# A change to a kernel

A Trainium2 kernel in raw Bass. Each change is traced through the code before it is run; then its result is given, and at the end why.

## The inputs

From the reference program:

~~~python
kernel_name = 'mk_conv_attn_hybrid_d2_conv_nchw384_r2_3d1904'
~~~

The reference program's inputs, by name, type and shape:

~~~text
x: float32 [16, 192, 32, 32]
L0_conv_ln_g: float32 [192, 32, 32]
L0_conv_ln_b: float32 [192, 32, 32]
L0_conv_wq_p: float32 [8, 24, 24]
L0_conv_bq_p: float32 [8, 24]
L0_conv_wq_d: float32 [192, 1, 3, 3]
L0_conv_bq_d: float32 [192]
L0_conv_wk_p: float32 [8, 24, 24]
L0_conv_bk_p: float32 [8, 24]
L0_conv_wk_d: float32 [192, 1, 3, 3]
L0_conv_bk_d: float32 [192]
L0_conv_wv_p: float32 [8, 24, 24]
L0_conv_bv_p: float32 [8, 24]
L0_conv_wv_d: float32 [192, 1, 3, 3]
L0_conv_bv_d: float32 [192]
L0_conv_alpha: float32 [8]
L0_conv_w_f: float32 [192, 192]
L0_conv_b_f: float32 [192]
L1_attn_W_qkv: float32 [576, 192]
L1_attn_W_proj: float32 [192, 192]
L1_attn_b_proj: float32 [192]
L1_ffn_gate_w: float32 [192, 4]
L1_ffn_gate_b: float32 [4]
L1_ffn_w1: float32 [4, 192, 768]
L1_ffn_b1: float32 [4, 768]
L1_ffn_w2: float32 [4, 768, 192]
L1_ffn_b2: float32 [4, 192]
~~~

## The kernel

This version passes the check below. Parts that the changes do not touch are left out, as marked.

~~~python
from contextlib import ExitStack
import concourse.bass as bass
from concourse import mybir
F32 = mybir.dt.float32
F32R = mybir.dt.float32r
BF16 = mybir.dt.bfloat16
I32 = mybir.dt.int32
U32 = mybir.dt.uint32
ALU = mybir.AluOpType
ACT = mybir.ActivationFunctionType
AX = mybir.AxisListType.X
NEG = -3.0e38
P = 128
BANK = 512
def hybrid_block_kernel(nc, x, ln_g, ln_b, conv_w, conv_bias_row, conv_taps, conv_bias, alpha_rows, w_f_t, b_f,
                        w_qkv_a, w_qkv_b, w_proj, w_proj_t, b_proj, gate_w_a, gate_w_b, gate_b, w1_a, w1_b, b1_t,
                        w2, b2, out):
    B, C, SH, SW = x.shape
# ... lines 19 to 25 left out
    XP = 1160
    SL = SH * PW
    TAPS = [3 * dy + dx for dy in range(3) for dx in range(3)]
    SHIFT = [PW * dy + dx for dy in range(3) for dx in range(3)]
    STACKS = [TAPS[:5], TAPS[5:]]
    KROWS = [(HC + 1) * len(s) for s in STACKS]
    H, D = 6, C // 6
    PAIR_GROUPS = 3
    SCALE = float(D) ** -0.5
    E = gate_w_a.shape[1]
    HID = w1_a.shape[1] // E
    J = HID // P
    CB = C - P
    CE = C + E
    QC = N // BANK
    TPC = BANK // P
    PAIRS = NH // 2
    W = 32
    ROUNDS = [(kind, n) for f in range(2) for kind, n in (("pair", 2 * f), ("pair", 2 * f + 1), ("values", f))]
    NR = len(ROUNDS)
    assert (N, C, CB, QC, HC * NH) == (1024, 192, 64, 2, C) and KROWS[0] <= P
# ... lines 47 to 52 stand in the diff
    EARLY = 5
    FRONT = EARLY + E
    FRONT_COL = NBLK + 1
    TABLE = FRONT_COL + 2 * FRONT
    scratch = nc.dram_tensor("padded_scratch", [C, XP], F32, kind="Internal").ap()
    inside_taps = nc.dram_tensor("inside_taps", [len(TAPS), SL], F32, kind="Internal").ap()
    routed = nc.dram_tensor("routed_rows", [NBLK * BANK, C], F32, kind="Internal").ap()
    answers = nc.dram_tensor("expert_rows", [NBLK * BANK, C], F32, kind="Internal").ap()
    zero_rows = nc.dram_tensor("zero_rows", [BANK, C], F32, kind="Internal").ap()
    tokens = nc.dram_tensor("token_rows", [B, P, NC, C], F32, kind="Internal").ap()
    with ExitStack() as ctx:
        base = (nc.sbuf_base + 31) // 32 * 32
        place = [0]
        def at(name, shape, dt, offset):
            return nc.alloc_sbuf_tensor_at(name, shape, dt, offset=base + offset)
        def size(shape, dt):
            n = 1
            for s in shape[1:]:
                n *= s
            return (n * (2 if dt == BF16 else 4) + 31) // 32 * 32
        def sb(name, shape, dt=F32):
            t = at(name, shape, dt, place[0])
            place[0] += size(shape, dt)
            return t
        def sb_split(name, shape):
            hi = sb(name + "_hi", shape, F32R)
            src = at(name + "_src", shape, F32, place[0])
# ... lines 80 to 88 left out
        assert 2 * PAIRS * RING + 2 * 4 * 2 * N <= place[0]
# ... lines 90 to 92 left out
        U = place[0]
# ... lines 94 to 97 left out
        assert TAB + size([1, TABLE], I32) <= place[0]
# ... lines 99 to 116 left out
        earlier = sb("earlier", [P, P])
        ones128 = sb("ones128", [P, P])
        before = sb("before", [P, E, E])
# ... lines 120 to 142 left out
        xn = at("xn", [HALF, 2, N], F32, place[0])
        v_sb = at("v_sb", [P, NC, C], F32, place[0])
        norm_sb = at("norm_sb", [P, 2 * P], F32, place[0] + 4 * NC * C)
        aT = at("aT", [P, 2 * P], F32, place[0] + 4 * NC * C + 4 * 2 * P)
        place[0] += 4 * 2 * N
        book_at = place[0]
        xpad = sb("xpad", [HALF, 2, XP])
        TP = slice(HALF, HALF + 1)
# ... lines 151 to 162 left out
        assert booked[0] <= place[0]
        R_T = place[0]
# ... lines 165 to 169 left out
        R = place[0]
        K = 1024
        QS = at("QS", [P, 2, H, BANK], F32R, R)
        qkt = at("qkt", [P, NC, PAIRS, P], F32, R)
        xhat = [at(f"xhat{j}", [P, TPC, 2 * P], F32, R + (68, 12)[j] * K) for j in range(2)]
        xhat2_at = [at("xhat2_0", [P, NC, C], F32, R + 16 * K)]
        routed_at = [R + 48 * K]
# ... lines 177 to 186 left out
        assert routed_at[0] <= R + 52 * K
        attn_t = at("attn_t", [2 * W, 2, P], F32, R + 22 * K)
        KS = at("KS", [P, H, N], F32R, R + 24 * K)
        qk_pair = [at(f"qk_pair{s}", [P, N], F32, R_T + 4 * K * s) for s in range(2)]
        QKh = at("QKh", [P, 3, N], F32R, R + 48 * K)
        QKl = at("QKl", [P, 3, N], F32R, R + 60 * K)
        vp = at("vp", [P, 2, N], F32, R + 54 * K)
        PT = [at(f"PT{h}", [P, NC, P], F32, R + (48 + 4 * h) * K) for h in range(H)]
        A_END = R + 72 * K
        assert base + A_END <= nc.sbuf_usable_end, (base + A_END, nc.sbuf_usable_end)
        wp_src = [at(f"wp_src{i}", [P, C], F32, R + 65 * K + 768 * i) for i in range(4)]
        bp_src = at("bp_src", [P, 2], F32, R + 69 * K)
        bp_row = at("bp_row", [P, 2, P], F32, R + 70 * K)
        bpb = at("bpb", [P, C], F32, R + 71 * K)
        wtap = [at(f"wtap{s}", [P, NH, CM], F32, R + 54 * K + 3 * K * s) for s in range(2)]
        mask_wide = at("mask_wide", [P, P], F32, R + 68 * K)
        inside = at("inside", [1, XP], F32, R + 60 * K)
        gw_bc = at("gate_w_bc", [P, C, E], F32, R + 51 * K)
        gtmp = at("gate_products", [P, E, C], F32, R_T + 8 * K)
        zeros = at("zeros", [P, TPC * C], F32, R + 48 * K)
        place[0] = TAB + size([1, TABLE], I32)
        bcur = [sb(f"bcur{n}", [P, BL]) for n in range(2)]
        cur = [sb(f"cur{n}", [P, 4 * W1L], F32R) for n in range(2)]
        assert place[0] <= book_end
        place[0] = book_end
        xgt = [sb(f"xgt{n}", [P, TPC, 2 * P]) for n in range(3)]
        X0 = [sb(f"X0_hi{n}", [P, BANK], F32R) for n in range(2)]
        X1 = [sb(f"X1_{n}", [P, BANK], F32R) for n in range(2)]
# ... lines 215 to 232 stand in the diff
            return ps[:, b * BANK:(b + n) * BANK]
        def sem(name):
            return ctx.enter_context(nc.semaphore(name))
        def sems(text):
            return map(sem, text.split())
        conv_ps, qkT_ps, logit_ps, attnT_ps, mix_ps, y_ps = sems("conv_ps qkT_ps logit_ps attnT_ps mix_ps y_ps")
        lnT_ps, qk_ps, v_ps, s_ps, pT_ps, pv_ps, norm_ps, o_ps, stat_ps, count_ps = sems(
            "lnT_ps qk_ps v_ps s_ps pT_ps pv_ps norm_ps o_ps stat_ps count_ps")
        conv_sb, e_sb, mix_sb, T_hi, qk_hi, v_done, exp_sb, PT_act, norm_cp, gexp_sb = sems(
            "conv_sb e_sb mix_sb T_hi qk_hi v_done exp_sb PT_act norm_cp gexp_sb")
        chain, qkT_sb, qkT_sb2, lm_sb, attn_sb, attnT_sb, y_sb, veps, xhat_sb, T_lo, qk_lo, mx_sb, PT_dve, linv_sb, at_sb, o_sb = sems(
            "chain qkT_sb qkT_sb2 lm_sb attn_sb attnT_sb y_sb veps xhat_sb T_lo qk_lo mx_sb PT_dve linv_sb at_sb o_sb")
        xtwice_sb = sem("xtwice_sb")
        veps2, xhat2_sb, gsub, rowsum_sb, count_sb, slot_sb, table_sb = sems(
            "veps2 xhat2_sb gsub rowsum_sb count_sb slot_sb table_sb")
        xstat, img_veps, xg_sb, xn_sb, xn_flat, wide_sb, rstd_sb, rstd2_sb, tb_sb, img_rstd = sems(
            "xstat img_veps xg_sb xn_sb xn_flat wide_sb rstd_sb rstd2_sb tb_sb img_rstd")
        ring_ld = [sem(f"ring_ld{p}") for p in range(PAIRS)]
        WAVES = [(0, 2 * P), (2 * P, BANK), (BANK, N)]
        key_ld = [[sem(f"key_ld{w}_{j}") for j in range(2)] for w in range(3)]
# ... lines 253 to 255 left out
        w_ld = {k: sem("w_ld_" + k) for k in "conv small proj qkv ln mask gate zero w1a w1b w2 bias".split()}
# ... lines 257 to 261 left out
        bcur_sb, xT_ps, xT_hi, xT_lo, up_ps, gelu_sb, lo_sb, down_ps, acc_ps, y_acc, yrow_sb = sems(
            "bcur_sb xT_ps xT_hi xT_lo up_ps gelu_sb lo_sb down_ps acc_ps y_acc yrow_sb")
# ... lines 264 to 291 left out
        def load_pairs(sp, i, h):
            sp.wait_ge(scr_w[h], 16 * (i + 1))
            for p in (2 * h, 2 * h + 1):
                for s, taps in enumerate(STACKS):
                    for j, tap in enumerate(taps):
# ... lines 297 to 302 left out
        def load_keys(queue, w, j, r, part):
            cols = slice(*WAVES[w])
            queue.dma_start(KS[D * r:D * (r + 1), j:H:2, cols].bitcast(F32),
                            part[64 + D * j:64 + D * (j + 1), :, cols].bitcast(F32)).then_inc(key_ld[w][j], 16)
        def load_queries(queue, w, j, r, part):
            cols, half = slice(*WAVES[w]), WAVES[w][0] // BANK
            inside_half = slice(WAVES[w][0] - BANK * half, WAVES[w][1] - BANK * half)
            queue.dma_start(QS[D * r:D * (r + 1), half, j:H:2, inside_half].bitcast(F32),
                            part[D * j:D * (j + 1), :, cols].bitcast(F32)).then_inc(query_ld[w][j], 16)
# ... lines 312 to 348 left out
        class Passage:
            def __init__(self, with_image):
                self.pieces, self.of, self.stat = [], [[] for _ in SOFT], {}
                taken = {"act": 0, "dve": 0}
                for n, (qc, h) in enumerate(SOFT):
# ... lines 354 to 386 left out
        UNITS = [(i, c) for i in range(B) for c in range(QC)]
# ... lines 388 to 392 left out
        def weights_of(r):
            return cur_early if r % 2 and r < EARLY else cur[r % 2]
        UNIT_OF = {finish_block(u): u for u in range(len(UNITS))}
        def acc_bank(r, tt):
            return 2 + (TPC * r + tt) % 5
        def wait_down(eng, n):
            if n % J == J - 1:
                eng.wait_ge(acc_ps, 2 * (n // J + 1))
            else:
                eng.wait_ge(down_ps, (J - 1) * (n // J) + n % J + 1)
        LATE = 7
        LATE_USES = []
        for r in range(-1, NBLK):
# ... lines 406 to 409 left out
            if r in UNIT_OF:
                LATE_USES += [("out", UNIT_OF[r], 0), ("out", UNIT_OF[r], 1)]
        LATE_USES += [("out", u, part) for u in range(len(UNITS)) if finish_block(u) >= NBLK for part in range(2)]
        @block.sync
        def _(sp):
# ... lines 415 to 422 left out
            for p in range(PAIRS):
                for s, taps in enumerate(STACKS):
# ... lines 425 to 432 left out
            sp.dma_start(gw_bc[:, P:C, :], gate_w_b[0:CB, :].partition_broadcast(P)).then_inc(w_ld["gate"], 16)
# ... lines 434 to 437 left out
            sp.dma_start(ident_g[P - HALF:HALF, HALF:HALF + E], gate_w_b[0:CB, :]).then_inc(w_ld["gate"], 16)
# ... lines 439 to 445 left out
            for i in range(B):
# ... lines 447 to 458 left out
                for j in range(2):
                    for r, part in enumerate((QKh, QKh, QKl)):
                        load_keys(sp, 1, j, r, part)
                for j in range(2):
                    for r, part in enumerate((QKh, QKl, QKh)):
                        load_queries(sp, 1, j, r, part)
                sp.wait_ge(qk_lo, NQ * (i + 1))
                for j in range(2):
                    for r, part in enumerate((QKh, QKh, QKl)):
                        load_keys(sp, 2, j, r, part)
# ... lines 469 to 471 left out
                for j in range(2):
                    for r, part in enumerate((QKh, QKl, QKh)):
                        load_queries(sp, 2, j, r, part)
# ... lines 475 to 480 left out
                else:
                    for n, part in enumerate((w1_a, w1_b)):
                        sp.dma_start(w_raw[:, :, (2 * n + 1) * W1L:(2 * n + 2) * W1L],
                                     part.rearrange("p (e f) -> p e f", e=E)).then_inc(w_ld["w1" + "ab"[n]], 16)
                    for e in range(E):
                        sp.dma_start(w_raw[:, e, 4 * W1L:WL].rearrange("p (j r c) -> p j r c", r=2, c=C)[:, :, 1, :],
                                     w2[:, J * e:J * (e + 1), :]).then_inc(w_ld["w2"], 16)
                    sp.dma_start(wb_all[:, :, 0:J], b1_t.rearrange("p (e j) -> p e j", e=E)).then_inc(w_ld["bias"], 16)
                    sp.dma_start(wb_all[:, :, J:BL], b2.partition_broadcast(P)).then_inc(w_ld["bias"], 16)
# ... lines 490 to 495 left out
            def load_weights(r):
                expert = sp.value_load(tab[0:1, expert_col(r):expert_col(r) + 1], min_val=0, max_val=E - 1)
                if r >= 2:
                    sp.wait_ge(up_ps, J * (r - 1))
                sp.dma_start(weights_of(r)[:, :].bitcast(F32), w_all[:, bass.ds(expert, 1), 0:4 * W1L].rearrange("p e f -> p (e f)").bitcast(F32)
                             ).then_inc(cur_ld[r % 2], 16)
            def load_block(r):
                if r >= 3:
                    sp.wait_ge(xT_ps, 2 * (r - 2))
                rows = block_rows_of(routed, r).rearrange("(p k) c -> p k c", k=TPC)
                sp.dma_start(xgt[r % 3][:, :, 0:C], rows).then_inc(xgt_ld[r % 3], 16)
                sp.dma_start(xgt[r % 3][:, :, C:2 * P], rows[:, :, P:C]).then_inc(xgt_ld[r % 3], 16)
# ... lines 508 to 537 left out
            for r in range(NBLK):
# ... lines 539 to 543 left out
                if r + 1 in UNIT_OF:
                    load_tokens(UNIT_OF[r + 1])
                if r:
                    store_block(r - 1)
                if r - 1 in UNIT_OF:
                    store_output(UNIT_OF[r - 1])
# ... lines 550 to 565 left out
        def _(pool):
# ... lines 567 to 624 left out
            def token_rstd(i, j):
                pool.wait_ge(veps, 2 * i + j + 1)
                ch = slice(TPC * j, TPC * (j + 1))
                g.tensor_tensor(rstd[:, 1, ch], rstd[:, 0, ch], minus_half[:, 0:TPC], ALU.pow).then_inc(rstd_sb, 1)
            def token_rstd2(i, j):
                pool.wait_ge(veps2, 2 * i + j + 1)
                ch = slice(TPC * j, TPC * (j + 1))
# ... lines 632 to 647 left out
            def split_first(e, n):
                split_weights(w_all[:, e, 2 * n * W1L:(2 * n + 1) * W1L],
                              w_all[:, e, (2 * n + 1) * W1L:(2 * n + 2) * W1L],
                              w_raw[:, e, (2 * n + 1) * W1L:(2 * n + 2) * W1L])
            def split_second(e):
                both, raw = (w[:, e, 4 * W1L:WL].rearrange("p (j r c) -> p j r c", r=2, c=C) for w in (w_all, w_raw))
# ... lines 654 to 681 left out
            def output_bias(i, j):
                ch = slice(TPC * j, TPC * (j + 1))
# ... lines 684 to 718 left out
            def copy_biases(r):
                expert = pool.value_load(tab[0:1, expert_col(r):expert_col(r) + 1], min_val=0, max_val=E - 1)
                if r >= 2:
                    pool.wait_ge(yrow_sb, 2 * (r - 1))
                g.tensor_copy(bcur[r % 2][:, :], wb_all[:, bass.ds(expert, 1), :].rearrange("p e f -> p (e f)")
# ... lines 724 to 738 left out
            pool.wait_ge(w_ld["bias"], 32)
# ... lines 740 to 751 left out
            for r in range(EARLY - 1, NBLK):
                if r + 1 < NBLK:
                    copy_biases(r + 1)
                if r + 2 in UNIT_OF:
                    fetch(UNIT_OF[r + 2])
# ... lines 757 to 760 left out
        def _(dve):
# ... lines 762 to 790 left out
            def shift(i, h):
# ... lines 792 to 798 left out
                rows = lambda a: a.rearrange("p (a b) -> p a b", b=SW)
                v.scalar_tensor_tensor(out=interior(h), in0=rows(x_sb[:, h, :]), scalar=img[:, 5:6],
                                       in1=rows(lnb[:, h, :]), op0=ALU.mult, op1=ALU.add).then_inc(xn_sb, 1)
# ... lines 802 to 820 left out
            for k, rows in enumerate((P, CB)):
                v.tensor_copy(bp_row[0:rows, k, :], bp_src[0:rows, k:k + 1].to_broadcast([rows, P])
# ... lines 823 to 834 left out
            def gate_columns(of, rows):
                link(v.tensor_tensor(gtmp[0:rows, :, :], of[:, 0:C].unsqueeze(1).to_broadcast([rows, E, C]),
                                     gw_bc[0:rows, :, :].rearrange("p c e -> p e c"), ALU.mult))
                link(v.tensor_reduce(of[:, C:CE], gtmp[0:rows, :, :], AX, ALU.add))
# ... lines 839 to 876 left out
            def token_stats(i, k, done, count, mv, veps_of, signal):
# ... lines 878 to 882 left out
                if k % TPC == TPC - 1:
                    link(v.bn_aggr(mv[:, k, :], tstat[:, k, :]))
                    ch = slice(k - TPC + 1, k + 1)
# ... lines 886 to 895 left out
            def low_channels(i, j):
                cols = slice(BANK * j, BANK * (j + 1))
# ... lines 898 to 1033 left out
            def slots(i):
                cols = slice(NC * i, NC * (i + 1))
# ... lines 1036 to 1042 left out
            def shares(i):
                cols = slice(NC * i, NC * (i + 1))
# ... lines 1045 to 1063 left out
            def front_table():
                places = order_r[TP, 0:FRONT]
                across = lambda a: a.unsqueeze(1).to_broadcast([1, FRONT, FRONT])
                down = lambda a: a.unsqueeze(2).to_broadcast([1, FRONT, FRONT])
# ... lines 1068 to 1072 left out
                link(v.tensor_tensor(at_place[TP, :, :], across(front_key[TP, :]), down(front_key[TP, :]), ALU.is_lt))
                link(v.tensor_reduce(front_rank[TP, :], at_place[TP, :, :], AX, ALU.add))
                for n, of in enumerate((tab_f[TP, 0:FRONT], places)):
                    link(v.tensor_tensor(at_place[TP, :, :], across(front_rank[TP, :]), down(places), ALU.is_equal))
# ... lines 1077 to 1103 left out
            for i in range(B):
# ... lines 1105 to 1178 left out
                for n, (qc, h) in enumerate(SOFT):
# ... lines 1180 to 1187 left out
                        second_normed(i, 0)
                for stage in range(H):
                    query_chunk(NC - 1, stage)
            def late_route(n):
                if n == 0:
                    second_normed(B - 1, 1)
                if n == 1:
                    routing(B - 1)
                if n == 3:
                    row_ranks(B - 1)
                if n == 5:
                    open_blocks(B - 1)
                if n == 7:
                    block_rows(B - 1)
                    slots(B - 1)
                if n == 9:
                    gate_weights(B - 1)
                if n == 11:
                    block_table(B - 1)
                    finish_table()
                if n == 13:
# ... lines 1209 to 1223 stand in the diff
                if pair == 0:
                    dve.wait_ge(bcur_sb, r + 1)
                    if r >= 2:
                        dve.wait_ge(yrow_st[r % 2], 16 * (r // 2))
                for tt in (2 * pair, 2 * pair + 1):
                    v.tensor_tensor(y_sb2[r % 2][:, tt, :], bank(acc_bank(r, tt))[:, 0:C], bcur[r % 2][:, J:BL],
                                    ALU.add).then_inc(y_acc, 1)
                for tt in (2 * pair, 2 * pair + 1):
                    dve.wait_ge(y_acc, TPC * r + tt + 1)
                    ins = v.tensor_tensor(y_sb2[r % 2][:, tt, :], bank(acc_bank(r, tt))[:, C:2 * C],
                                          y_sb2[r % 2][:, tt, :], ALU.add)
                ins.then_inc(yrow_sb, 1)
            def combine(u, kk, a):
                i, c = UNITS[u]
                col = NC * i + TPC * c + kk
                if (kk, a) == (0, 0):
                    dve.wait_ge(tt_ld[u % 2], 16 * (u // 2 + 1))
                    dve.wait_ge(got_ld[u % 2], 16 * 2 * TPC * (u // 2 + 1))
                if a:
                    dve.wait_ge(comb, 2 * TPC * u + kk + 1)
                v.scalar_tensor_tensor(out=tt_sb[u % 2][:, kk, :], in0=got[u % 2][:, kk, a, :],
                                       scalar=share[:, a, col:col + 1], in1=tt_sb[u % 2][:, kk, :],
                                       op0=ALU.mult, op1=ALU.add).then_inc(comb, 1)
            TERMS = [(kk, a) for a in range(2) for kk in range(TPC)]
            low_x(0, 0)
            gating(B - 1)
# ... lines 1250 to 1263 stand in the diff
                if j in (1, 2, 3) and r in UNIT_OF:
                    for kk, a in TERMS[2 * j:2 * j + 2]:
                        combine(UNIT_OF[r], kk, a)
            for pair in range(2):
                answer(NBLK - 1, pair)
            for u in range(len(UNITS)):
                if finish_block(u) >= NBLK:
                    for kk, a in TERMS:
                        combine(u, kk, a)
        @block.scalar
        def _(act):
            a = nc.scalar
            def conv_out(i, r):
                kind, n = ROUNDS[r]
                act.wait_ge(conv_ps, NR * i + r + 1)
                if kind == "pair" and n >= 2:
                    act.wait_ge(qkT_ps, 2 * (PAIRS * i + n - 1))
                if i == 0 and r == 0:
                    act.wait_ge(w_ld["small"], 16 * 14)
                col = n if kind == "pair" else PAIRS + n
                dst = qk_pair[n % 2][:, :] if kind == "pair" else vp[:, n, :]
                a.activation(dst, bank(2 * (r % 2), 2), ACT.Identity, bias=convb[:, col:col + 1]).then_inc(conv_sb, 1)
            def conv_qk(i, p):
                act.wait_ge(qkT_ps, 2 * (PAIRS * i + p) + 2)
                a.activation(qkt[:, TPC:NC, p, :], bank(5).rearrange("p (k c) -> p k c", c=P), ACT.Copy
                             ).then_inc(qkT_sb2, 1)
            def channel_exp(i, f):
                act.wait_ge(lm_sb, 2 * i + f + 1)
                a.activation(lm[:, f, :], lm[:, f, :], ACT.Exp, bias=sm[:, f:f + 1],
                             accum_out=sm[:, 2 + f:3 + f]).then_inc(e_sb, 1)
            def mixing(i, f):
                act.wait_ge(mix_ps, 2 * i + f + 1)
                a.activation(mix[:, f, :], bank(6 + f)[:, 2 * P:2 * P + CE], ACT.Copy).then_inc(mix_sb, 1)
# ... lines 1297 to 1299 left out
            def high_channels(i, j):
                for n, dst in enumerate((T0, T1)):
                    act.wait_ge(lnT_ps, 4 * i + 2 * j + n + 1)
                    a.activation(dst[:, BANK * j:BANK * (j + 1)], bank(NORM_BANK[j] + n), ACT.Copy).then_inc(T_hi, 1)
            def values_out(i, k):
                act.wait_ge(v_ps, NC * i + k + 1)
                a.activation(v_sb[:, k, :], bank(value_bank(k))[:, 0:C], ACT.Copy).then_inc(v_done, 1)
            def exponentials(i, n):
# ... lines 1308 to 1311 left out
                a.activation(p_sb[n % NP][:, 0:P * (qc + 1)], score_place(n), ACT.Exp, bias=nmx[:, qc, h:h + 1],
                             accum_out=ls[:, qc, h:h + 1]).then_inc(exp_sb, 1)
            def blocks_out(i, n):
                qc, h = SOFT[n]
                for t in passage(i).of[n]:
                    eng, count, k0, nb = passage(i).pieces[t]
                    if eng == "act":
# ... lines 1319 to 1323 left out
                        a.activation(PT[h][:, k0:k0 + nb, :],
                                     bank(pass_bank(t))[:, 0:P * nb].rearrange("p (k q) -> p k q", q=P), ACT.Copy
                                     ).then_inc(PT_act, 1)
            def norms_out(i, qc):
# ... lines 1328 to 1330 left out
                a.activation(norm_sb[:, :], acc_of(qc)[:, 2 * P:4 * P], ACT.Copy).then_inc(norm_cp, 1)
            act.wait_ge(setup_pool, 1)
            for s, taps in enumerate(STACKS):
                nt = len(taps)
                for j, tap in enumerate(taps):
# ... lines 1336 to 1348 left out
            a.dma_start(wp_src[1][0:CB, :], w_proj[P:C, :]).then_inc(w_ld["proj"], 16)
            a.dma_start(wp_src[2][0:P, :], w_proj_t[0:P, :]).then_inc(w_ld["proj"], 16)
            a.dma_start(wp_src[3][0:CB, :], w_proj_t[P:C, :]).then_inc(w_ld["proj"], 16)
            a.dma_start(bp_src[:, 0:1], b_proj[0:P].rearrange("(p a) -> p a", a=1)).then_inc(w_ld["proj"], 16)
            a.dma_start(bp_src[0:CB, 1:2], b_proj[P:C].rearrange("(p a) -> p a", a=1)).then_inc(w_ld["proj"], 16)
# ... lines 1354 to 1364 left out
            for i in range(B):
# ... lines 1366 to 1380 left out
                for n in range(NQ):
# ... lines 1382 to 1387 left out
                        act.wait_ge(w_ld["zero"], 16)
                    act.wait_ge(qk_ps, NQ * i + n + 1)
                    a.activation(QKh[:, f, BANK * nh:BANK * (nh + 1)], bank(n % 4), ACT.Copy).then_inc(qk_hi, 1)
                    if n == QK_FIRST:
                        for k in range(2, 4):
                            values_out(i, k)
                for k in range(4, NC):
                    values_out(i, k)
                for n, (qc, h) in enumerate(SOFT):
                    exponentials(i, n)
                    if n:
                        blocks_out(i, n - 1)
                    if qc and h == 2:
                        norms_out(i, qc - 1)
                blocks_out(i, NU - 1)
                if i + 1 < B:
                    for r in range(2):
                        conv_out(i + 1, r)
                norms_out(i, NC - 1)
            def high_x(r, half):
# ... lines 1408 to 1414 stand in the diff
                    act.wait_ge(out_st[u % 2], 32 * (u // 2))
                dst, rows = ((outs_a, P), (outs_b, CB))[part]
                a.activation(dst[u % 2][:, :], bank(LATE)[0:rows, :], ACT.Copy).then_inc(outs_sb, 1)
            for half in range(2):
                high_x(0, half)
            gate_exp(B - 1)
            for n in range(NT):
                r, j = n // J, n % J
# ... lines 1423 to 1439 stand in the diff
            for u in range(len(UNITS)):
                if finish_block(u) >= NBLK:
                    for part in range(2):
                        outputs(u, part)
        @block.tensor
        def _(pe):
            t = nc.tensor
            pe.wait_ge(setup_pool, 2)
            average_mean(pe, 0, 4)
            average_var(pe, 0, 4)
            pe.wait_ge(w_ld["proj"], 16 * 7)
            pe.wait_ge(setup_dve, 4)
            wa, wb, wta, wtb = wp_src[0], wp_src[1][0:CB, :], wp_src[2], wp_src[3][0:CB, :]
            for b, rows, la, lb in ((5, P, wa[:, 0:P], wb[:, 0:P]), (6, CB, wa[:, P:C], wb[:, P:C]),
                                    (7, P, bp_row[:, 0, :], bp_row[0:CB, 1, :])):
                t.matmul(bank(b)[0:rows, 0:C], la, wta[:, :], start=True, stop=False, skip_group_check=True)
                last = t.matmul(bank(b)[0:rows, 0:C], lb, wtb, start=False, stop=True, skip_group_check=True)
                if rows == CB:
                    t.matmul(bank(b)[CB:P, 0:C], la, wta[:, :], start=True, stop=False, skip_group_check=True)
                    last = t.matmul(bank(b)[CB:P, 0:C], lb, wtb, start=False, stop=True, skip_group_check=True)
# ... lines 1460 to 1463 left out
            def conv(i, r):
# ... lines 1465 to 1474 left out
                for nh in range(QC):
                    for s in range(2):
                        for j, (h, c0) in enumerate(tiles):
                            rhs = ring[h // 2][s][0:KROWS[s], h % 2, :].rearrange(
                                "p (a b) -> p a b", b=PW)[:, SH // QC * nh:SH // QC * (nh + 1), 0:SW]
                            last = t.matmul(bank(2 * (r % 2) + nh)[W * j:W * (j + 1), :],
                                            wconv[s][0:KROWS[s], h, c0:c0 + W], rhs,
                                            start=s == 0, stop=s == 1, skip_group_check=True)
                last.then_inc(conv_ps, 1)
            def conv_transposes(i, p):
# ... lines 1485 to 1487 left out
                for half, read in enumerate((qkT_sb, qkT_sb2)):
                    if p:
                        pe.wait_ge(read, PAIRS * i + p)
                    for kk in range(TPC):
                        k = TPC * half + kk
                        last = t.transpose(bank(4 + half)[:, P * kk:P * (kk + 1)],
                                           qk_pair[p % 2][:, P * k:P * (k + 1)], ident[:, :])
                    last.then_inc(qkT_ps, 1)
            def channel_products(i, f):
# ... lines 1497 to 1502 left out
                for k in range(NC):
                    for j in range(2):
                        last = t.matmul(bank(6 + f)[2 * W * j:2 * W * (j + 1), 0:2 * W], qkt[:, k, 2 * f + j, 2 * W:P],
                                        qkt[:, k, 2 * f + j, 0:2 * W], start=k == 0, stop=k == NC - 1,
                                        skip_group_check=True)
# ... lines 1508 to 1511 left out
            def mixing(i, f):
                pe.wait_ge(attnT_sb, 2 * i + f + 1)
                for j in range(2):
                    last = t.matmul(bank(6 + f)[2 * W * j:2 * W * (j + 1), 2 * P:2 * P + CE],
                                    attn_t[:, f, 2 * W * j:2 * W * (j + 1)], wf_t[:, 2 * f + j, :],
                                    start=True, stop=True, skip_group_check=True)
                last.then_inc(mix_ps, 1)
            def input_and_first_heads(i, k):
                o = bank(token_bank(k))
                t.matmul(o[:, 0:HALF], xn[:, 0, P * k:P * (k + 1)], ident[0:HALF, 0:HALF],
                         start=True, stop=False, skip_group_check=True)
                t.matmul(o[:, C:CE], xn[:, 0, P * k:P * (k + 1)], gcol[:, :], start=False, stop=False,
                         skip_group_check=True)
                t.matmul(o[:, HALF:CE], xn[:, 1, P * k:P * (k + 1)], ident_g[:, :], start=False, stop=False,
                         skip_group_check=True)
                t.matmul(o[:, 0:CE], vp[:, 0, P * k:P * (k + 1)], mix[:, 0, :], start=False, stop=False,
                         skip_group_check=True)
            def last_heads(i, k):
                t.matmul(bank(token_bank(k))[:, 0:CE], vp[:, 1, P * k:P * (k + 1)], mix[:, 1, :], start=False, stop=True,
                         skip_group_check=True).then_inc(y_ps, 1)
# ... lines 1532 to 1541 left out
            def queries_keys(i, n):
# ... lines 1543 to 1547 left out
                for m, (act_part, w_part) in enumerate(qkv):
# ... lines 1549 to 1552 left out
                    last = t.matmul(bank(n % 4), w_part[:, P * f:P * (f + 1)],
                                    act_part[:, BANK * nh:BANK * (nh + 1)], start=m == 0, stop=m == 4)
                last.then_inc(qk_ps, 1)
            def values_of_tokens(i, k):
                if value_bank(k) in [value_bank(m) for m in range(k)]:
                    pe.wait_ge(v_done, NC * i + max(m for m in range(k) if value_bank(m) == value_bank(k)) + 1)
                for m, (act_part, w_part) in enumerate(qkv):
                    last = t.matmul(bank(value_bank(k))[:, 0:C], act_part[:, P * k:P * (k + 1)],
# ... lines 1561 to 1575 left out
            def query_scores(i, n):
# ... lines 1577 to 1585 left out
                for k0 in range(0, P * (qc + 1), BANK):
                    keys = min(BANK, P * (qc + 1) - k0)
                    t.matmul(o[:, k0:k0 + keys], QS[0:96, qc // TPC, h, P * (qc % TPC):P * (qc % TPC + 1)], KS[0:96, h, k0:k0 + keys],
                             start=True, stop=k0 + keys < P * (qc + 1), skip_group_check=True)
                t.matmul(o[:, P * qc:P * (qc + 1)], ident_bf[:, :], keep_q[:, :], start=False, stop=True,
                         skip_group_check=True).then_inc(s_ps, 1)
# ... lines 1592 to 1607 left out
            def four_heads(i, qc):
# ... lines 1609 to 1613 left out
                for kb in range(qc + 1):
                    for h in range(4):
                        last = t.matmul(acc_of(qc)[D * h:D * (h + 1), 0:P], v_sb[:, kb, D * h:D * (h + 1)],
                                        PT[h][:, kb, :], start=kb == 0, stop=kb == qc, skip_group_check=True)
                last.then_inc(pv_ps, 1)
            def two_heads(i, qc):
                blocks_taken(i, H * qc + 5)
                for kb in range(qc + 1):
                    for j in range(2):
                        row, h = 2 * D * (kb % 2) + D * j, 4 + j
                        last = t.matmul(acc_of(qc)[row:row + D, P:2 * P], v_sb[:, kb, D * h:D * (h + 1)],
                                        PT[h][:, kb, :], start=kb < 2, stop=kb + 2 > qc, skip_group_check=True)
                last.then_inc(pv_ps, 1)
            def norms(i, qc):
                pe.wait_ge(wide_sb, NC * i + qc + 1)
                for half in range(2):
                    last = t.transpose(acc_of(qc)[:, P * (2 + half):P * (3 + half)],
                                       linv_wide[:, 4 * half:4 * (half + 1), :].rearrange("p h d -> p (h d)"),
                                       ident[:, :])
                last.then_inc(norm_ps, 1)
            def output_projection(i, qc):
                pe.wait_ge(at_sb, NC * i + qc + 1)
                rows = P if qc else 2 * D
                o = acc_of(qc)[:, 0:CE]
                t.matmul(o, aT[:, 0:P], w2pa[:, :], start=True, stop=False, skip_group_check=True)
                t.matmul(o, aT[0:rows, P:2 * P], w2pb[0:rows, :], start=False, stop=True, skip_group_check=True
                         ).then_inc(o_ps, 1)
            def counts(i):
# ... lines 1642 to 1647 left out
                t.matmul(o[:, 0:E], earlier[:, :], rowsum[:, :], start=True, stop=True, skip_group_check=True)
                t.matmul(o[:, E:2 * E], ones128[:, :], rowsum[:, :], start=True, stop=True, skip_group_check=True
# ... lines 1650 to 1653 left out
            for i in range(B):
# ... lines 1655 to 1704 left out
                for n, (qc, h) in enumerate(SOFT):
# ... lines 1706 to 1712 left out
                    if h == 5:
                        four_heads(i, qc)
                    if qc and h == 1:
                        two_heads(i, qc - 1)
                        norms(i, qc - 1)
                    if qc and h == 3:
                        output_projection(i, qc - 1)
                if i + 1 < B:
                    conv(i + 1, 1)
                two_heads(i, NC - 1)
                norms(i, NC - 1)
                if i + 1 < B:
                    conv_transposes(i + 1, 0)
                output_projection(i, NC - 1)
            pe.wait_ge(o_sb, NC * B)
            pe.wait_ge(w_split, 1)
            pe.wait_ge(front_sb, 1)
            def late_free(use):
                n = LATE_USES.index(use)
                if not n:
                    return
# ... lines 1734 to 1740 stand in the diff
                    pe.wait_ge(outs_sb, 2 * idx + part + 1)
            def x_transposes(r, half):
                late_free(("x", r, half))
                if half == 0:
                    pe.wait_ge(xgt_ld[r % 3], 32 * (r // 3 + 1))
                for tt in range(TPC):
                    last = t.transpose(bank(LATE)[:, P * tt:P * (tt + 1)], xgt[r % 3][:, tt, P * half:P * (half + 1)],
                                       ident[:, :])
                last.then_inc(xT_ps, 1)
            def out_transposes(u, part):
                late_free(("out", u, part))
                pe.wait_ge(comb, 2 * TPC * (u + 1))
                c0, rows = ((0, P), (P, CB))[part]
                for kk in range(TPC):
# ... lines 1755 to 1774 stand in the diff
                    "p e f -> p (e f)")
                pe.wait_ge(gelu_sb, n + 1)
                for pair in pairs:
                    for tt in (2 * pair, 2 * pair + 1):
                        if j == 0:
# ... lines 1780 to 1791 stand in the diff
                    elif pair == 1:
# ... lines 1793 to 1820 stand in the diff
                        out_transposes(u, part)
def kernel(**inputs):
    import numpy as np
    import concourse.bacc as bacc
    from concourse.bass_utils import run_bass_kernel_spmd
    a = {k: np.asarray(v) for k, v in inputs.items()}
    f = np.float32
    nh, hc = a["L0_conv_bq_p"].shape
    kinds = "qkv"
    def per_kind(parts):
        pad = np.zeros(parts[0].shape[:-1] + (32 - hc,), f)
        return np.ascontiguousarray(np.concatenate([parts[0], pad, parts[1], pad, parts[2]], axis=-1))
    conv_w = per_kind([a[f"L0_conv_w{k}_p"].transpose(2, 0, 1) for k in kinds])
    conv_bias_row = per_kind([a[f"L0_conv_b{k}_p"] for k in kinds])
    conv_taps = per_kind([a[f"L0_conv_w{k}_d"].reshape(nh, hc, 9).transpose(2, 0, 1) for k in kinds])
    conv_bias = np.ascontiguousarray(per_kind([a[f"L0_conv_b{k}_d"].reshape(nh, hc) for k in kinds]).T)
    alpha_rows = np.ascontiguousarray(np.repeat(a["L0_conv_alpha"], hc).reshape(2, -1).T)
    w = a["L1_attn_W_qkv"].reshape(6, 3, -1, a["L1_attn_W_qkv"].shape[1])
    c = w.shape[-1]
    k_, q_, v_ = (w[:, n].reshape(-1, c) for n in range(3))
    w_qkv = np.concatenate([part[64 * g:64 * (g + 1)] for g in range(3) for part in (q_, k_)] + [v_]).T
# ... lines 1842 to 1864 left out
~~~

## The check

Each version is built for the chip and then run in the instruction-level simulator with its race detector on. The run must end, and the outputs must be finite and agree with the reference within bounds. A version can fail by a data race, a semaphore race, a deadlock, NaN or inf, wrong values, a read of memory that it has not written, or a refusal by the build. The simulator fills memory that was never written with NaN and refuses most reads of bytes that still belong to an earlier tile.

## Change 1, to the kernel above

~~~diff
--- before.py
+++ after.py
@@ -47,6 +47,7 @@
     NBLK = 2 * B * N // BANK + E - 1
     OPENED = 2 * N // BANK
     NT = NBLK * J
+    GS = 3
     W1L = HID
     WL = 4 * W1L + J * 2 * C
     BL = J + C
@@ -215,18 +216,20 @@
         X2 = [sb(f"X2_lo{n}", [P, BANK], F32R) for n in range(2)]
         xhat2_at.append(at("xhat2_1", [P, NC, C], F32, place[0]))
         assert place[0] + 4 * NC * C <= R + 12 * K
+        X3 = [at(f"X3_hi{n}", [P, BANK], F32R, R + 12 * K + 2 * K * n) for n in range(2)]
         place[0] = max(place[0], R + 22 * K)
         g32 = sb("g32", [P, 2, BANK])
-        g_hi = sb("g_hi", [P, 2, BANK], F32R)
-        g_lo = sb("g_lo", [P, 2, BANK], F32R)
+        g_hi = sb("g_hi", [P, GS, BANK], F32R)
+        g_lo = sb("g_lo", [P, GS, BANK], F32R)
         y_sb2 = [sb(f"y_rows{n}", [P, TPC, C]) for n in range(2)]
+        got_at = place[0]
         got = [sb(f"got{n}", [P, TPC, 2, C]) for n in range(2)]
         tt_sb = [sb(f"tokens{n}", [P, TPC, C]) for n in range(2)]
         outs_a = [sb(f"outs_a{n}", [P, BANK]) for n in range(2)]
         outs_b = [sb(f"outs_b{n}", [CB, BANK]) for n in range(2)]
         assert base + place[0] <= nc.sbuf_usable_end, (base + place[0], nc.sbuf_usable_end)
-        cur_early = at("cur_early", [P, 4 * W1L], F32R, place[0] - 2 * 4 * (BANK + BANK))
-        assert place[0] - 2 * 4 * (BANK + BANK) + 4 * 4 * W1L <= A_END
+        cur_early = at("cur_early", [P, 4 * W1L], F32R, R + 52 * K)
+        assert got_at <= R + 52 * K and R + 52 * K + 4 * 4 * W1L <= place[0]
         ctx.enter_context(nc.sbuf_tensor("whole_map", [P, max(A_END, place[0]) // 4], F32))
         ps = ctx.enter_context(nc.psum_tensor("ps", [P, 8 * BANK], F32))
         def bank(b, n=1):
@@ -1209,15 +1212,15 @@
                     shares(B - 1)
             def low_part(n):
                 dve.wait_ge(gelu_sb, n + 1)
-                v.tensor_tensor(g_lo[:, n % 2, :], g32[:, n % 2, :], g_hi[:, n % 2, :].bitcast(F32),
+                v.tensor_tensor(g_lo[:, n % GS, :], g32[:, n % 2, :], g_hi[:, n % GS, :].bitcast(F32),
                                 ALU.subtract).then_inc(lo_sb, 1)
             def low_x(r, half):
-                dve.wait_ge(xT_hi, 2 * r + half + 1)
+                dve.wait_ge(xT_hi, 3 * r + half + 1)
                 if half == 0:
                     v.tensor_tensor(X2[r % 2][:, :], bank(LATE), X0[r % 2][:, :].bitcast(F32), ALU.subtract
                                     ).then_inc(xT_lo, 1)
                 else:
-                    v.tensor_tensor(X1[r % 2][64:P, :], bank(LATE)[64:P, :], X1[r % 2][64:P, :].bitcast(F32),
+                    v.tensor_tensor(X1[r % 2][64:P, :], bank(LATE)[64:P, :], X3[r % 2][64:P, :].bitcast(F32),
                                     ALU.subtract).then_inc(xT_lo, 1)
             def answer(r, pair):
                 dve.wait_ge(acc_ps, 2 * r + pair + 1)
@@ -1250,14 +1253,12 @@
             low_x(0, 1)
             for n in range(NT):
                 r, j = n // J, n % J
-                if j == 0 and r:
-                    answer(r - 1, 0)
                 low_part(n)
-                if j == 0 and r:
-                    answer(r - 1, 1)
+                if j in (0, 1) and r:
+                    answer(r - 1, j)
                 late_route(n)
-                if j in (2, 4) and r + 1 < NBLK:
-                    low_x(r + 1, j // 4)
+                if j in (2, 3) and r + 1 < NBLK:
+                    low_x(r + 1, j - 2)
                 if j == J - 1 and r + 1 in UNIT_OF:
                     for kk, a in TERMS[0:2]:
                         combine(UNIT_OF[r + 1], kk, a)
@@ -1408,7 +1409,9 @@
                 act.wait_ge(xT_ps, 2 * r + half + 1)
                 if r >= 2:
                     act.wait_ge(up_ps, J * (r - 1))
-                a.activation((X0, X1)[half][r % 2][:, :], bank(LATE), ACT.Copy).then_inc(xT_hi, 1)
+                a.activation((X0, X3)[half][r % 2][:, :], bank(LATE), ACT.Copy).then_inc(xT_hi, 1)
+                if half:
+                    a.activation(X1[r % 2][0:CB, :], bank(LATE)[0:CB, :], ACT.Copy).then_inc(xT_hi, 1)
             def outputs(u, part):
                 act.wait_ge(outT_ps, 2 * u + part + 1)
                 if u >= 2 and part == 0:
@@ -1423,17 +1426,18 @@
                 act.wait_ge(up_ps, n + 1)
                 if j == 0:
                     act.wait_ge(bcur_sb, r + 1)
+                if n >= GS:
+                    wait_down(act, n - GS)
                 if n >= 2:
-                    wait_down(act, n - 2)
                     act.wait_ge(lo_sb, n - 1)
                 b1 = bcur[r % 2][:, j:j + 1]
                 a.activation(g32[:, n % 2, :], bank(n % 2), ACT.Gelu, bias=b1)
-                a.activation(g_hi[:, n % 2, :], bank(n % 2), ACT.Gelu, bias=b1).then_inc(gelu_sb, 1)
-                if j in (2, 4) and r + 1 < NBLK:
-                    high_x(r + 1, j // 4)
+                a.activation(g_hi[:, n % GS, :], bank(n % 2), ACT.Gelu, bias=b1).then_inc(gelu_sb, 1)
+                if j in (2, 3) and r + 1 < NBLK:
+                    high_x(r + 1, j - 2)
                 if j == 5 and r in UNIT_OF:
                     outputs(UNIT_OF[r], 0)
-                if j == 0 and r - 1 in UNIT_OF:
+                if j == 1 and r - 1 in UNIT_OF:
                     outputs(UNIT_OF[r - 1], 1)
             if NBLK - 1 in UNIT_OF:
                 outputs(UNIT_OF[NBLK - 1], 1)
@@ -1734,7 +1738,7 @@
                 kind, idx, part = LATE_USES[n - 1]
                 if kind == "x":
                     pe.wait_ge(xT_lo, 2 * idx + part + 1)
-                    pe.wait_ge(xT_hi, 2 * idx + part + 1)
+                    pe.wait_ge(xT_hi, 3 * idx + 2 * part + 1)
                 elif kind == "count":
                     pe.wait_ge(count_sb, B)
                 else:
@@ -1755,20 +1759,26 @@
                     last = t.transpose(bank(LATE)[0:rows, P * kk:P * (kk + 1)], tt_sb[u % 2][:, kk, c0:c0 + rows],
                                        ident[:, :])
                 last.then_inc(outT_ps, 1)
-            def up(n):
-                r, j = n // J, n % J
-                if n >= 2:
-                    pe.wait_ge(gelu_sb, n - 1)
+            def up_pair(p):
+                r, j = 2 * p // J, 2 * p % J
+                w = weights_of(r)
+                x0, x1, x2, x3 = X0[r % 2], X1[r % 2], X2[r % 2], X3[r % 2]
                 if j == 0:
                     pe.wait_ge(cur_ld[r % 2], 16 * (r // 2 + 1))
-                    pe.wait_ge(xT_hi, 2 * (r + 1))
-                    pe.wait_ge(xT_lo, 2 * (r + 1))
-                w = weights_of(r)
-                x0, x1, x2 = X0[r % 2], X1[r % 2], X2[r % 2]
-                for m, (act_part, part) in enumerate(((x0, 0), (x0, 1), (x2, 0), (x1, 2), (x1, 3))):
-                    last = t.matmul(bank(n % 2), w[:, W1L * part + P * j:W1L * part + P * (j + 1)], act_part[:, :],
-                                    start=m == 0, stop=m == 4)
-                last.then_inc(up_ps, 1)
+                    pe.wait_ge(xT_hi, 3 * r + 1)
+                    pe.wait_ge(xT_lo, 2 * r + 1)
+                for q in range(2):
+                    if p:
+                        pe.wait_ge(gelu_sb, 2 * p + q - 1)
+                    for m, (act_part, part) in enumerate(((x0, 0), (x0, 1), (x2, 0), (x1, 2))):
+                        if (j, q, m) == (0, 0, 3):
+                            pe.wait_ge(xT_hi, 3 * (r + 1))
+                            pe.wait_ge(xT_lo, 2 * (r + 1))
+                        t.matmul(bank(q), w[:, W1L * part + P * (j + q):W1L * part + P * (j + q + 1)], act_part[:, :],
+                                 start=m == 0, stop=False, skip_group_check=True)
+                for q, (rows, x1_hi) in enumerate(((slice(0, CB), x1), (slice(CB, P), x3))):
+                    t.matmul(bank(q), w[rows, W1L * 3 + P * (j + q):W1L * 3 + P * (j + q + 1)], x1_hi[rows, :],
+                             start=False, stop=True, skip_group_check=True).then_inc(up_ps, 1)
             def down(n, pairs, expert):
                 r, j = n // J, n % J
                 w2j = w_all[:, bass.ds(expert, 1), 4 * W1L + 2 * C * j:4 * W1L + 2 * C * (j + 1)].rearrange(
@@ -1780,12 +1790,12 @@
                             pos = TPC * r + tt - 5
                             if pos >= 0:
                                 pe.wait_ge(yrow_sb, 2 * (pos // TPC) + pos % TPC // 2 + 1)
-                        t.matmul(bank(acc_bank(r, tt))[:, 0:2 * C], g_hi[:, n % 2, P * tt:P * (tt + 1)], w2j,
+                        t.matmul(bank(acc_bank(r, tt))[:, 0:2 * C], g_hi[:, n % GS, P * tt:P * (tt + 1)], w2j,
                                  start=j == 0, stop=False, skip_group_check=True)
                     if pair == 0:
                         pe.wait_ge(lo_sb, n + 1)
                     for tt in (2 * pair, 2 * pair + 1):
-                        last = t.matmul(bank(acc_bank(r, tt))[:, 0:C], g_lo[:, n % 2, P * tt:P * (tt + 1)],
+                        last = t.matmul(bank(acc_bank(r, tt))[:, 0:C], g_lo[:, n % GS, P * tt:P * (tt + 1)],
                                         w2j[:, 0:C], start=False, stop=j == J - 1, skip_group_check=True)
                     if j == J - 1:
                         last.then_inc(acc_ps, 1)
@@ -1793,28 +1803,22 @@
                         last.then_inc(down_ps, 1)
             for half in range(2):
                 x_transposes(0, half)
-            up(0)
+            up_pair(0)
             for n in range(NT):
                 r, j = n // J, n % J
-                begins = r > 0 and j == 0
+                if j % 2 == 0 and n + 2 < NT:
+                    up_pair(n // 2 + 1)
                 if r == FRONT and j == 0:
                     pe.wait_ge(table_sb, 1)
                 if j == 0:
                     expert = pe.value_load(tab[0:1, expert_col(r):expert_col(r) + 1], min_val=0, max_val=E - 1)
-                if n + 1 < NT and not (r > 0 and j == 1):
-                    up(n + 1)
-                if j in (1, 3) and r + 1 < NBLK:
-                    x_transposes(r + 1, j // 3)
-                if j in (4, 5) and r in UNIT_OF:
-                    out_transposes(UNIT_OF[r], j - 4)
-                if begins:
-                    down(n, [0], expert)
-                    up(n + 2)
-                    down(n, [1], expert)
-                else:
-                    down(n, [0, 1], expert)
+                down(n, [0, 1], expert)
+                if j in (0, 1) and r + 1 < NBLK:
+                    x_transposes(r + 1, j)
                 if n == 4:
                     counts(B - 1)
+                if j in (3, 5) and r in UNIT_OF:
+                    out_transposes(UNIT_OF[r], (j - 3) // 2)
             for u in range(len(UNITS)):
                 if finish_block(u) >= NBLK:
                     for part in range(2):
~~~

### Trace

1. The hunks, in order.
- `GS = 3`: a new constant, the slot count of `g_hi` and `g_lo`.
- Allocation: `X3` (2 x 2 KiB) at R+12K. `g_hi` and `g_lo` grow by 2 KiB each, and `got_at` is recorded. `cur_early` moves to R+52K with new asserts.
- DVE: `low_part` uses `n % GS`. `low_x` waits on `3*r+half+1` and reads `X3`. Answers sit at j=0 and j=1, `low_x` at j=2 and j=3.
- ACT: half 1 of `high_x` writes `X3`, then `X1[0:CB]`. The down wait becomes n-GS. `high_x` is at j=2,3 and part 1 of `outputs` at j=1.
- PE: `late_free` waits `3*idx+2*part+1`. `up` becomes `up_pair`. `down` uses `% GS`. The main loop is reordered.

2. Space, with J=6 (HID=768, inferred from `j == 5` standing for the last tile) and W1L=768. From R+22K: g32 to 26K, g_hi to 32K, g_lo to 38K, y rows to 44K (`got_at`), got to 56K, tokens to 62K, outs_a to 66K, outs_b to 70K. `A_END` is R+72K and is already asserted, so the total fits. `cur_early` is 12 KiB, R+52K to R+64K. The asserts read 44<=52 and 64<=70, and both hold.

3. Does `X3` (R+12K..16K) meet live data? `xhat2_1` ends by assert at or below R+12K and `xhat2_0` starts at R+16K. `qkt`, QS and `xhat[1]` lie over it. PE reads QS before `pe.wait_ge(o_sb, NC * B)` and the late transposes, and ACT writes X3 only after `xT_ps`. MATMULs complete in order (the Trainium skill's TensorE page), so those reads have finished. The names at lines 177 to 186 are left out. The assert `routed_at[0] <= R + 52 * K` shows a running address that started at 48K. Closed on the printed lines.

4. Does the moved `cur_early` collide? It now covers PT1..PT3, where it used to cover R+58K..70K, that is PT2..PT5. The wait before its first load is left out. Any wait that covered the last PT5 read in `two_heads(NC-1)` also covers PT1, read earlier on PE by `four_heads`. Late routing scratch stays below 52K. It now also overlaps got[1], the tokens and outs_a[0]. It is read for r=1 and r=3. The printed pool loop starts at r=4 and fetches `UNIT_OF[r+2]`, so finish blocks are 6 or later. `load_weights(5)` waits `up_ps` 24, which is every up of blocks 0..3. `load_tokens(UNIT_OF[r+1])` runs at SP r>=5; its place after `load_weights(5)` rests on left-out lines, but a load for block 5 belongs before it. On pool, `copy_biases(5)` waits `yrow_sb` 8, four answered blocks, before the fetch at r=4. ACT writes outs_a after `up_ps` waits far past 24. Closed.

5. `xT_hi` counts. Block r gives X0 at 3r+1, X3 at 3r+2, X1[0:64] at 3r+3, all from ACT, a strict FIFO. `low_x(r,0)` waits 3r+1 and `low_x(r,1)` waits 3r+2, when X3 is written. `late_free` for part 0 waits 3idx+1 and for part 1 3idx+3, beyond the last ACT read of the bank. `up_pair` waits 3r+1 before x0 and x2, and 3r+3 with `xT_lo` 2r+2 at (j,q,m)=(0,0,3), before the first x1. No count is short.

6. Can ACT and DVE collide in bank 7? The copy of rows 0:64 into X1 may run while DVE subtracts rows 64:128. ACT reads quadrants 0 and 1, DVE quadrants 2 and 3. The Trainium skill's PSUM page measures different quadrants of one bank as clean. The earlier full-bank ACT copy is covered by the wait for 3r+2. The X1 halves written are disjoint. DVE's overwrite of X1[64:] against block r-2 follows ACT's `up_ps >= J*(r-1)` through `xT_hi`. Closed.

7. Arithmetic of `up_pair`. `xgt` holds channels 128..191 twice, so rows 0:64 and 64:128 of the transpose are equal. Before, x1 = [hi; lo] met part 2 (weight high) and part 3 (weight low). Part 2 gives lo*w_hi only if `w1_b` repeats its rows. The host lines are left out, but the old low half would be meaningless otherwise. Now bank 0 adds w_lo[0:64]*x1[0:64] and bank 1 adds w_lo[64:128]*x3[64:128]; both are hi*w_lo. Dropped is lo*w_lo, a second-order residue. Row starts 0 and 64 are legal tile positions, and the two row tiles write different banks. x3[0:64] is never read. `start` is on m=0 alone in each bank. Values hold.

8. Slots. gelu(n) waits down(n-3), which frees g_hi[n%3]. g_lo[n%3] is written after gelu(n), so it inherits that. g32[n%2] needs low_part(n-2), given by `lo_sb >= n-1`. First trip with a wait: n=3 waits `down_ps` 1. At n=8, n-3=5 takes the `acc_ps >= 2` branch. For the bank reuse, `up_pair(p)` waits `gelu_sb` 2p-1 for q=0 and 2p for q=1, i.e. gelus 2p-2 and 2p-1. `up_ps` rises q=0 then q=1, matching n+1.

9. Deadlock, middle block r. At n=6r PE issues `up_pair(3r+1)` and waits gelu(6r+1). That needs up 6r+1 (issued at 6r-2), down(6r-2) and low_part(6r-1); all are earlier. `down(6r)` needs answer(r-1,0), after low_part(6r), and for tt=3 answer(r-1,1), after low_part(6r+1), which needs only gelu(6r+1). Fine.
`x_transposes(r+1,0)` may wait outputs(u,1), on ACT right after gelu(6r+1). `x_transposes(r+1,1)` at 6r+1 needs `high_x` and `low_x` at j=2. These need gelu(6r+2), whose up was issued at 6r and whose down(6r-1) is past. `low_x(r+1,1)` at j=3 needs gelu(6r+3), which waits down(6r): issued. `up_pair(3r+3)` at 6r+4 waits gelu(6r+5), which waits down(6r+2) and low_part(6r+3). Both are free.

10. Out and count uses. The combine terms end at DVE j=3, and `out_transposes(u,0)` comes after down at j=3. Part 1 at j=5 waits outputs(u,0), which follows gelu(6r+5) and down(6r+2). For r=0 the order is x(1,0), x(1,1), then counts after n=4, the same order as before. `late_route(3)` precedes counts and late_route(5) follows them. PE at n=4 needs low_part(4), which is ahead. No cycle.

11. The ends. NT=6*NBLK is even. The last pair is issued at n=NT-4 and guarded by `n + 2 < NT`. Every p is issued once. The final answers and outputs are unchanged. SP waits of block r reach `yrow_sb` 2r (DVE at 6r+1) and outputs(u,1) (ACT at 6r+1), both before the weights of r+1 are needed at 6r+4. The SP lines 539 to 543 are left out, but either order of the load within the loop closes.

12. Weighing. No fault was found. The riskiest new access is the X1[0:CB] copy beside DVE's read of the same bank. It closes by `[0:CB]` against `[64:P]` in different quadrants, and `3*idx + 2*part + 1` guards reuse. Next is the token area under `cur_early`, closed by the `up_ps` wait of `load_weights(5)`. The forecast is a pass. What doubt remains lies in left-out lines and in whether the checker treats bank conflicts by quadrant.

Verdict before the run: it passes the check (chance of passing: 83 in 100).

### Result

The version passed the check. It also gave the right result on a Trainium2 chip.

## Why change 1 passed

A near version failed with a data race:

~~~text
PsumBankConflict: PSUM bank conflict (core 0): DVE READ(ps) and the earlier Activation READ(ps) both use PSUM bank 7, partitions 64-95, and nothing orders them: the earlier instruction is Activation instruction #2237 and engine DVE is only synchronized with Activation instructions through #2236.
Prior Instruction I-25271 : ACT Activation out=[dt.float32r@X3_hi0_198_set+32768:[[512, 64], [1, 512]]] in=[dt.float32@ps_set+265728:[[4096, 64], [1, 512]], 0, 1, 0] func=ActivationFunctionType.Copy  update:S[xT_hi]++1
[cut]
~~~

From that version to this one:

~~~diff
--- before.py
+++ after.py
@@ -1221,5 +1221,5 @@
                                     ).then_inc(xT_lo, 1)
                 else:
-                    v.tensor_tensor(X1[r % 2][64:P, :], bank(LATE)[64:P, :], X1[r % 2][64:P, :].bitcast(F32),
+                    v.tensor_tensor(X1[r % 2][64:P, :], bank(LATE)[64:P, :], X3[r % 2][64:P, :].bitcast(F32),
                                     ALU.subtract).then_inc(xT_lo, 1)
             def answer(r, pair):
@@ -1410,7 +1410,7 @@
                 if r >= 2:
                     act.wait_ge(up_ps, J * (r - 1))
-                a.activation((X0, X1)[half][r % 2][:, :], bank(LATE), ACT.Copy).then_inc(xT_hi, 1)
+                a.activation((X0, X3)[half][r % 2][:, :], bank(LATE), ACT.Copy).then_inc(xT_hi, 1)
                 if half:
-                    a.activation(X3[r % 2][CB:P, :], bank(LATE)[CB:P, :], ACT.Copy).then_inc(xT_hi, 1)
+                    a.activation(X1[r % 2][0:CB, :], bank(LATE)[0:CB, :], ACT.Copy).then_inc(xT_hi, 1)
             def outputs(u, part):
                 act.wait_ge(outT_ps, 2 * u + part + 1)
~~~

The easiest place to break is bank 7 (`LATE`) when half 1 of an x block is drained. ACT now makes two copies: the whole bank into `X3`, raising `xT_hi` to 3r+2, then `bank(LATE)[0:CB, :]` into `X1`, raising it to 3r+3. DVE's `low_x(r, 1)` waits only for `3 * r + half + 1`, which is 3r+2, so it may read `bank(LATE)[64:P, :]` while the second copy runs.

That is legal only because the second copy stays on partitions 0 to 63. The PSUM page states the rule and the message applies it: two engines conflict on one bank within the same 32-partition quadrant, and two reads also count.

In the near version the second copy was `X3[r % 2][CB:P, :]` from `bank(LATE)[CB:P, :]`. DVE's wait covered the first copy (`only synchronized with Activation instructions through #2236`) but not #2237, and both read partitions 64-95.

Exchanging the roles of `X1` and `X3` moves the unwaited copy to the other quadrants. DVE then subtracts `X3[64:P]`, which the copy it waited for has written. Bank reuse by PE is held by `3 * idx + 2 * part + 1`, 3·idx+3 for part 1.

The trace in hindsight. The forecast was right. Step 6 decided it: it names the unwaited second ACT copy, puts it in quadrants 0 and 1 against DVE's 2 and 3, and closes the full copy by the wait for 3r+2. The doubt in step 12, whether the checker goes by quadrant, is settled: the near message names partitions 64-95, and this version passes with both engines on bank 7. Step 4 (guard on the first `cur_early` load, order of `load_tokens`, extent of the routing scratch), step 3 (names left out) and step 7 (repeated rows of `w1_b`) rested on left-out lines. The simulator pass supports them, and the chip run gave the right result.

To carry over. When one PSUM drain is split into two copies on one engine and a reader on another engine waits for the first only, check that the second copy's partitions share no 32-partition quadrant of that bank with the reader, even if both only read.
